# A change to a kernel

A Trainium2 kernel in raw Bass. Each change is traced through the code before it is run; then its result is given, and at the end why.

## The inputs

From the reference program:

~~~python
kernel_name = 'mk_vit_tower_cls_d2_tok_img768_r4_66144b'
~~~

The reference program's inputs, by name, type and shape:

~~~text
x: float32 [32, 3, 64, 64]
cls_tok: float32 [1, 1, 192]
L0_tok_W: float32 [192, 768]
L0_tok_b: float32 [192]
L0_attn_w_qkv: float32 [192, 576]
L0_attn_b_qkv: float32 [576]
L0_attn_w_l: float32 [12, 12]
L0_attn_b_l: float32 [12]
L0_attn_w_w: float32 [12, 12]
L0_attn_b_w: float32 [12]
L0_attn_w_proj: float32 [192, 192]
L0_attn_b_proj: float32 [192]
L0_ffn_norm_scale: float32 [192]
L0_ffn_gate_w: float32 [16, 192]
L0_ffn_gate_b: float32 [16]
L0_ffn_mlp1_w: float32 [16, 768, 192]
L0_ffn_mlp1_b: float32 [16, 768]
L0_ffn_mlp2_w: float32 [16, 192, 384]
L0_ffn_mlp2_b: float32 [16, 192]
L1_attn_Wb: float32 [192, 192]
L1_attn_bb: float32 [192]
L1_attn_Wd: float32 [192, 1]
L1_attn_bd: float32 [1]
L1_attn_Wi: float32 [192, 192]
L1_attn_bi: float32 [192]
L1_attn_gamma: float32 [192]
L1_attn_beta: float32 [192]
L1_ffn_router_w: float32 [192, 8]
L1_ffn_wi: float32 [8, 192, 768]
L1_ffn_wo: float32 [8, 768, 192]
~~~

## The kernel

This version passes the check below. Parts that the changes do not touch are left out, as marked.

~~~python
import math
from contextlib import ExitStack
import concourse.bass as bass
from concourse import mybir
F32 = mybir.dt.float32
F32R = mybir.dt.float32r
BF16 = mybir.dt.bfloat16
I32 = mybir.dt.int32
ALU = mybir.AluOpType
ACT = mybir.ActivationFunctionType
AX_X = mybir.AxisListType.X
IMAGES, PATCHES, DIM = 32, 16, 192
SEQ = PATCHES + 1
# ... lines 14 to 16 left out
NTILES = -(-IMAGES // IMG_TILE)
TILE_IMGS = [min(IMG_TILE, IMAGES - IMG_TILE * i) for i in range(NTILES)]
ROWS = [n * SEQ for n in TILE_IMGS]
HALF = TOKENS // 2
KA, KB = 128, DIM - 128
# ... lines 22 to 25 left out
HROWS = HG * SEQ
HD = HG * HDIM
# ... lines 28 to 33 left out
W1C = 768
W2C0, W2C1 = C0 * DIM, C1 * DIM
NBLK = DIM // 3
# ... lines 37 to 42 left out
def layout(blocks):
    at, out = 0, {}
    for name, n in blocks:
        out[name] = (at, n)
        at += n
    return out, at
# ... lines 49 to 55 left out
RW, RW_COLS = layout([
    ("ones", 128), ("bv", DIM), ("bw", HEADS * SEQ), ("b2", DIM)])
def build(nc, xp, tokw, rows, pk1, pk2, w0, w1, out):
    ctx = ExitStack()
    with ctx:
        def sb(name, shape, dt=F32, stack=ctx):
            return stack.enter_context(nc.sbuf_tensor(name, shape, dt))
        def sem(name):
            return ctx.enter_context(nc.semaphore(name))
# ... lines 65 to 72 left out
        mv = sb("mv", [128, NTILES, 2])
        sd = sb("sd", [128, NTILES])
        rstd = sb("rstd", [128, NTILES])
        rstd3 = sb("rstd3", [128, NTILES])
        rms = sb("rms", [128, NTILES])
        rrms = sb("rrms", [128, NTILES])
        gl = sb("gl", [128, NTILES, E0])
        gmax = sb("gmax", [128, NTILES])
        gsum = sb("gsum", [128, NTILES])
        grec = sb("grec", [128, NTILES])
        gexp = sb("gexp", [128, NTILES, E0])
        top8 = sb("top8", [128, NTILES, 8])
        above = sb("above", [128, NTILES, E0])
        equal = sb("equal", [128, NTILES, E0])
        same = [sb(f"same{k}", [128, NTILES, E0]) for k in range(2)]
        count = sb("count", [128, NTILES])
        comb = sb("comb", [128, NTILES, E0])
        eps_t = sb("eps_t", [128, 1])
        eps2_t = sb("eps2_t", [128, 1])
        hpi_t = sb("hpi_t", [128, 1])
        eps_col, half_pi_col = eps_t[:, 0:1], hpi_t[:, 0:1]
        comb_t = sb("comb_t", [16, TOKENS])
        at_row = sb("at_row", [128, TOKENS])
        at_col = sb("at_col", [128, 1])
        later = sb("later", [128, 128], BF16)
        all_ones = sb("all_ones", [128, 128], BF16)
        falling = sb("falling", [128, NTILES, E1])
        falling_in = sb("falling_in", [128, NTILES, E1])
        hot = sb("hot", [128, E1, NTILES], BF16)
        counts = sb("counts", [E1 * NTILES, 128], BF16)
        place = sb("place", [128, NTILES])
        place_i = sb("place_i", [128, NTILES], I32)
        ends = sb("ends", [1, E1 + 1])
        over = sb("over", [1, 4, E1])
        offs = sb("offs", [1, E1 + 2], I32)
# ... lines 108 to 114 stand in the diff
        raw2 = [sb(f"raw2_{k}", [128, W2C1]) for k in range(2)]
        w1_hi = [sb(f"w1_hi{k}", [128, 2 * W1C], F32R) for k in range(2)]
        w1_lo = [sb(f"w1_lo{k}", [128, 2 * W1C], F32R) for k in range(2)]
        early = ExitStack()
        pk1_sb = sb("pk1_sb", [128, PK1_COLS], stack=early)
        xp_sb = sb("xp_sb", [128, PIXC * TOKENS], stack=early)
        tokw_sb = sb("tokw_sb", [128, PIXC + 1, DIM], stack=early)
        q_sb = sb("q_sb", [128, 2, TOKENS], stack=early)
        bv_rows = sb("bv_rows", [128, DIM], stack=early)
        wq_hi = sb("wq_hi", [128, 2, 3 * DIM], F32R, stack=early)
        wq_lo = sb("wq_lo", [128, 2, 3 * DIM], F32R, stack=early)
        k_sb = sb("k_sb", [128, 2, TOKENS], stack=early)
        v_pad = sb("v_pad", [128, NTILES, HEADS, 32], stack=early)
        sco = sb("sco", [128, 4, HALF], stack=early)
        lg = sb("lg", [128, 4, HALF], stack=early)
        prob = sb("prob", [128, 4, HALF], stack=early)
        smax = sb("smax", [128, 4, IMAGES // 2], stack=early)
        ssum = sb("ssum", [128, 4, IMAGES // 2], stack=early)
        srec = sb("srec", [128, 4, IMAGES // 2], stack=early)
        lmix = sb("lmix", [128, 2, HG * 2, SEQ], stack=early)
        wmix = sb("wmix", [128, 2, HG * 2, SEQ], stack=early)
        abd = [sb(f"abd{k}", [128, HEADS, TILE], stack=early) for k in range(3)]
        qd = sb("qd", [128, 2, IMAGES, HROWS], stack=early)
        early.close()
        scan = ExitStack()
        bvec = sb("bvec", [128, 3, HALF], stack=scan)
        bsq = sb("bsq", [128, 3, HALF], stack=scan)
        bun = sb("bun", [128, 3, HALF], stack=scan)
        qv = sb("qv", [128, 3, HALF], stack=scan)
        dq = sb("dq", [128, 3, HALF], stack=scan)
        wq = sb("wq", [128, 3, HALF], stack=scan)
        qq = sb("qq", [128, 3, HALF], stack=scan)
        qx = sb("qx", [128, 3, HALF], stack=scan)
        dec = sb("dec", [128, HALF], stack=scan)
# ... lines 149 to 180 left out
        ps = ctx.enter_context(nc.psum_tensor("ps", [128, 8, 512], F32))
# ... lines 182 to 194 left out
        def tile_cols(i):
            return slice(TILE * i, TILE * i + ROWS[i])
        tokw_in, rows_in, pk1_in, pk2_in, ident_in = (sem(n) for n in ("tokw_in", "rows_in", "pk1_in", "pk2_in", "ident_in"))
        xp_in = [sem(f"xp_in{i}") for i in range(NTILES)]
        cleared = sem("cleared")
        tok_mm, dve_step = sem("tok_mm"), sem("dve_step")
        ln = [dict(mean=sem(f"ln{k}_mean"), sd=sem(f"ln{k}_sd"), xn=sem(f"ln{k}_xn")) for k in range(5)]
        tr = [dict(mm=sem(f"tr{k}_mm"), act=sem(f"tr{k}_act"), dve=sem(f"tr{k}_dve")) for k in range(5)]
        qk_mm, q_ready, k_ready, v_mm, v_ready = (sem(n) for n in ("qk_mm", "q_ready", "k_ready", "v_mm", "v_ready"))
        qd_ready, sc_mm, sco_ready, mixes_ready, lg_mm, lg_ready = (sem(n) for n in (
            "qd_ready", "sc_mm", "sco_ready", "mixes_ready", "lg_mm", "lg_ready"))
        lg_shift, exp_ready, prob_ready = (sem(n) for n in ("lg_shift", "exp_ready", "prob_ready"))
        mix_mm, abd_ready, abd_act, proj_mm = (
            sem(n) for n in ("mix_mm", "abd_ready", "abd_act", "proj_mm"))
        rms_sd, rms_rs, scaled_ready, t_ready = (sem(n) for n in ("rms_sd", "rms_rs", "scaled_ready", "t_ready"))
        wq_split, p2_split, v_out, qkv_in, bv_in = (sem(n) for n in ("wq_split", "p2_split", "v_out", "qkv_in", "bv_in"))
        rt = [dict(mm=sem(f"rt{k}_mm"), shift=sem(f"rt{k}_shift"), exp=sem(f"rt{k}_exp")) for k in range(2)]
        comb_ready = sem("comb_ready")
        b1_ready, hx_ready, hb_ready = (sem(n) for n in ("b1_ready", "hx_ready", "hb_ready"))
        ct_mm, ct_ready, acc_ready, ot_mm = (sem(n) for n in ("ct_mm", "ct_ready", "acc_ready", "ot_mm"))
        comb_out, bc_mm = sem("comb_out"), sem("bc_mm")
        comb_in = [sem(f"comb_in{k}") for k in range(3)]
        moe = [dict(raw1=[sem(f"m{k}_raw1_{j}") for j in range(2)], raw2=[sem(f"m{k}_raw2_{j}") for j in range(2)],
                    **{n: sem(f"m{k}_{n}") for n in names})
               for k, names in enumerate((
                   ("w1_hi", "w1_lo", "w2_hi", "w2_lo", "up", "gact", "lin", "scaled", "clamp", "aval", "hid_hi", "hid_lo", "down"),
                   ("w1_hi", "w1_lo", "w2_hi", "w2_lo", "up", "hid_hi", "hid_lo", "down", "y_act", "y_dve")))]
        wall_mm, bvec_ready, dec_ready, inj_ready = (sem(n) for n in ("wall_mm", "bvec_ready", "dec_ready", "inj_ready"))
        nsq_ready, norm_ready, ang_ready, sin_ready = (
            sem(n) for n in ("nsq_ready", "norm_ready", "ang_ready", "sin_ready"))
        scan_step = [sem(f"scan_step{k}") for k in range(2)]
        base2_ready, hz_act, hz_dve, ht_mm, ht_ready = (
            sem(n) for n in ("base2_ready", "hz_act", "hz_dve", "ht_mm", "ht_ready"))
        cat_hi, cat_lo, hot_ready, count_mm, count_out, place_mm, pick_ready, sort_mm, xs_act, xs_dve = (
            sem(n) for n in ("cat_hi", "cat_lo", "hot_ready", "count_mm", "count_out", "place_mm", "pick_ready", "sort_mm",
# ... lines 230 to 235 stand in the diff
        UP_BANKS = (0, 1, 2, 6)
        Y_BANKS = ((4, 5), (3, 7))
        FINAL_BANKS = (0, 1, 2, 6, 3)
        ACC_BANKS = (0, 1, 2, 3)
        OUT_BANKS = (4, 5, 6, 7, 0)
        QUARTERS = (0, 2, 1, 3)
        CLEARED = 12
        SCORE_BANKS = (5, 6, 7, 0)
        MIXED_BANKS = (1, 2, 3, 4)
        HEADS_BANKS = (5, 6, 7, 3, 4)
        ATTEND_BANKS = (0, 1, 2, 3, 4)
        PROJ_BANKS = (5, 6, 7, 0, 1)
        TURN_BANKS = {0: (0, 1, 2, 3, 4), 2: (2, 3, 4, 5, 6), 3: (1, 2, 3, 4, 5), 4: (5, 6, 7, 0, 1)}
        QKV_AT = slice(PK1["wqkv_a"][0], PK1["wqkv_b"][0] + 3 * DIM)
        QKV_TAIL = slice(PK1["wqkv_b"][0], QKV_AT.stop)
        SPLIT2_TAIL = slice(PK2["wall_b"][0], PK2_COLS)
        GATE_MAX = LIMIT / (1.0 + math.exp(-1.702 * LIMIT))
        LAYERS = [
            dict(E=E0, C=C0, W2=W2C0, dram=w0, s=moe[0]),
            dict(E=E1, C=C1, W2=W2C1, dram=w1, s=moe[1]),
        ]
        def periods(eng, n_experts, period, ahead=2):
            period(0, 0, 0, 0, True, True)
            period(1, 1, 0, 1, True, True)
            with eng.Fori(0, n_experts // 2 - 2) as i:
                period(2 * i + 2, 0, i + 1, 2, True, True)
                period(2 * i + 3, 1, i + 1, 2, True, True)
            period(n_experts - 2, 0, n_experts // 2 - 1, 2, True, ahead == 1)
            period(n_experts - 1, 1, n_experts // 2 - 1, 2, True, False)
            period(n_experts, 0, n_experts // 2, 2, False, False)
        block = ctx.enter_context(nc.Block())
        @block.sync
        def _(sp):
            sp.dma_start(tokw_sb[:], tokw.rearrange("p (c d) -> p c d", d=DIM)).then_inc(tokw_in, 16)
            for i in range(NTILES):
                cols = slice(PIXC * TILE * i, PIXC * (TILE * i + ROWS[i]))
                sp.dma_start(xp_sb[:, cols], xp[:, cols]).then_inc(xp_in[i], 16)
            sp.dma_start(pk1_sb[:, QKV_AT.start:QKV_TAIL.start], pk1[:, QKV_AT.start:QKV_TAIL.start]).then_inc(qkv_in, 16)
            for half in (slice(0, KB), slice(KB, 128)):
                sp.dma_start(pk1_sb[half, QKV_TAIL], pk1[0:KB, QKV_TAIL]).then_inc(qkv_in, 16)
            sp.dma_start(pk1_sb[:, QKV_AT.stop:PK1_COLS], pk1[:, QKV_AT.stop:PK1_COLS]).then_inc(pk1_in, 16)
            sp.dma_start(bv_rows[:], rows[0:1, RW["bv"][0]:RW["bv"][0] + DIM].partition_broadcast(128)).then_inc(bv_in, 16)
            sp.dma_start(rows_sb[:], rows).then_inc(rows_in, 16)
            sp.dma_start(wmix[HROWS:HROWS + 1, 0].rearrange("p g n -> p (g n)"),
                         rows[0:1, RW["bw"][0]:RW["bw"][0] + HEADS * SEQ]).then_inc(rows_in, 16)
            sp.dma_start(pk2_sb[:, 0:SPLIT2_TAIL.start], pk2[:, 0:SPLIT2_TAIL.start]).then_inc(pk2_in, 16)
            for half in (slice(0, KB), slice(KB, 128)):
                sp.dma_start(pk2_sb[half, SPLIT2_TAIL], pk2[0:KB, SPLIT2_TAIL]).then_inc(pk2_in, 16)
            def load1(layer, dram, e, k):
                sp.dma_start(raw1[k][:], dram[bass.ds(e, 1), :, 0:2 * W1C].rearrange("a p c -> (a p) c"))\
                  .then_inc(layer["s"]["raw1"][k], 16)
            def load2(layer, dram, e, k):
                n = layer["W2"]
                sp.dma_start(raw2[k][:, 0:n], dram[bass.ds(e, 1), :, 2 * W1C:2 * W1C + n].rearrange("a p c -> (a p) c"))\
                  .then_inc(layer["s"]["raw2"][k], 16)
            for n, layer in enumerate(LAYERS):
                s = layer["s"]
                for k in range(2):
                    if n:
                        sp.wait_ge(LAYERS[0]["s"]["w1_hi"], 2 * (E0 - 1 + k))
                        sp.wait_ge(LAYERS[0]["s"]["w1_lo"], 2 * (E0 - 1 + k))
# ... lines 297 to 301 left out
                if n == 0:
                    with sp.Fori(0, E0 // 2 - 1) as i:
                        for k in range(2):
                            sp.wait_ge(s["w1_hi"], 4 * i + 2 * k + 2)
                            sp.wait_ge(s["w1_lo"], 4 * i + 2 * k + 2)
# ... lines 307 to 310 left out
            for b in range(2, BLOCKS):
# ... lines 312 to 315 left out
                sp.wait_ge(s["w1_hi"], 2 * b - 2)
                sp.wait_ge(s["w1_lo"], 2 * b - 2)
# ... lines 318 to 323 left out
        def _(act):
# ... lines 325 to 331 left out
            def high_turned(k, i):
                act.wait_ge(tr[k]["mm"], i + 1)
                act.activation(xs[:, :, tile_cols(i)], ps[:, TURN_BANKS[k][i], 0:256].rearrange("p (c t) -> p c t", c=2)
                               [:, :, 0:ROWS[i]], ACT.Copy).then_inc(tr[k]["act"], 1)
            def split_w1(layer, e, k, pair, reused):
                s = layer["s"]
                act.wait_ge(s["raw1"][k], 16 * pair + 16)
                if reused:
                    act.wait_ge(s["up"], 6 * e - 6)
                for a in (0, W1C):
                    act.activation(w1_hi[k][:, a:a + W1C], raw1[k][:, a:a + W1C], ACT.Copy).then_inc(s["w1_hi"], 1)
# ... lines 343 to 349 left out
            act.activation(wq_hi[:].rearrange("p c n -> p (c n)"), pk1_sb[:, QKV_AT], ACT.Copy).then_inc(wq_split, 1)
# ... lines 351 to 359 left out
            for i, r in enumerate(ROWS):
                act.wait_ge(v_mm, i + 1)
                act.activation(v_pad[0:r, i].rearrange("p (q o) (k d) -> p q (o k) d", o=2, k=2)[:, :, 0:4:3, :],
                               ps[0:r, i, 0:DIM].rearrange("p (q o d) -> p q o d", o=2, d=HDIM), ACT.Copy).then_inc(v_out, 1)
            split_w1(LAYERS[0], 0, 0, 0, False)
            split_w1(LAYERS[0], 1, 1, 0, False)
            def scores_out(n):
                act.wait_ge(sc_mm, n + 1)
                act.activation(sco[0:HROWS, QUARTERS[n], :], ps[0:HROWS, SCORE_BANKS[n], 0:HALF], ACT.Copy)\
                   .then_inc(sco_ready, 1)
            def mixed_out(n):
                act.wait_ge(lg_mm, n + 1)
                at = QUARTERS[n]
                act.activation(lg[0:HROWS, at, :], ps[0:HROWS, MIXED_BANKS[n], 0:HALF], ACT.Identity,
                               bias=p1("bl")[0:HROWS, at // 2:at // 2 + 1]).then_inc(lg_ready, 1)
# ... lines 375 to 377 left out
            def spread(i):
                r, ni = ROWS[i], TILE_IMGS[i]
                act.wait_ge(mix_mm, i + 1)
                if i >= 3:
                    act.wait_ge(tr[1]["mm"], i - 2)
                for b in range(ni):
                    ins = act.activation(abd[i % 3][0:r, :, b * SEQ:(b + 1) * SEQ],
                                         ps[0:r, HEADS_BANKS[i], 0:HEADS * SEQ].rearrange("p (g n) -> p g n", n=SEQ),
                                         ACT.Copy, scale=p1("mask", r)[:, b:b + 1])
                ins.then_inc(abd_act, 1)
            def attended_out(i):
                act.wait_ge(tr[1]["mm"], i + 1)
                act.activation(xt[:, 0, tile_cols(i)], ps[:, ATTEND_BANKS[i], 0:ROWS[i]], ACT.Copy).then_inc(tr[1]["act"], 1)
# ... lines 391 to 398 left out
            act.activation(p2_hi[:], pk2_sb[:, PK2["wall_a"][0]:PK2_COLS], ACT.Copy).then_inc(p2_split, 1)
            scores_out(3)
            mixed_out(2)
            mixed_out(3)
            exp_scores(2)
            exp_scores(3)
            spread(1)
            attended_out(0)
            attended_out(1)
            spread(3)
            attended_out(2)
            def rms_root(i):
                r = ROWS[i]
                act.wait_ge(ln[1]["mean"], i + 1)
                act.activation(rms[0:r, i:i + 1], mv[0:r, i, 1:2], ACT.Sqrt, scale=1.0 + EPS, bias=eps2_t[0:r, :])\
                   .then_inc(rms_sd, 1)
            def rms_scaled(i):
                r = ROWS[i]
                act.wait_ge(rms_rs, i + 1)
                act.wait_ge(scaled_ready, i + 1)
                act.activation(xw[0:r, i, :], xw[0:r, i, :], ACT.Copy, scale=rrms[0:r, i:i + 1]).then_inc(t_ready, 1)
            attended_out(3)
            rms_root(0)
            attended_out(4)
            rms_scaled(0)
            rms_root(1)
            rms_scaled(1)
            rms_root(2)
            high_turned(2, 0)
            rms_scaled(2)
            rms_root(3)
            high_turned(2, 1)
            rms_scaled(3)
            rms_root(4)
            high_turned(2, 2)
            rms_scaled(4)
            high_turned(2, 3)
# ... lines 436 to 441 stand in the diff
            def period0(p, k, pair, age, has_up, has_next):
                layer, s = LAYERS[0], moe[0]
                def gated(c):
                    act.wait_ge(s["up"], 6 * p + 2 * c + 1)
                    if age:
                        act.wait_ge(s["aval"], C0 * p - C0 + c + 1)
                    act.activation(gact[:, c, :].rearrange("p (a b) -> p a b", a=2), ps[:, 4:6, 0:HALF],
                                   ACT.Gelu_apprx_sigmoid, bias=b1x[:, bass.ds(6 * p + c, 1)]).then_inc(s["gact"], 1)
                def linear(c, e, old):
                    act.wait_ge(s["up"], 6 * e + 2 * c + 2)
                    if old:
                        act.wait_ge(s["hid_lo"], C0 * e - C0 + c + 1)
                    act.activation(lin[:, c, :].rearrange("p (a b) -> p a b", a=2), ps[:, 6:8, 0:HALF],
                                   ACT.Identity, bias=b1x[:, bass.ds(6 * e + 3 + c, 1)]).then_inc(s["lin"], 1)
                def high(c, e, old):
                    act.wait_ge(s["aval"], C0 * e + c + 1)
                    if old:
                        act.wait_ge(s["down"], 6 * e - 6 + 2 * c + 2)
                    act.activation(hid_hi[0][:, c, :], lin[:, c, :], ACT.Copy).then_inc(s["hid_hi"], 1)
                def split_w1_half(a):
                    n = moe[0 if has_next else 1]
                    act.wait_ge(n["raw1"][1 - k], 16 * (pair + k) + 16 if has_next else 16)
                    act.wait_ge(s["up"], 6 * p)
                    act.activation(w1_hi[1 - k][:, a:a + W1C], raw1[1 - k][:, a:a + W1C], ACT.Copy).then_inc(n["w1_hi"], 1)
                def split_w2_whole():
                    act.wait_ge(s["raw2"][k], 16 * pair + 16)
                    if age > 1:
                        act.wait_ge(s["down"], 6 * p - 6)
                    act.activation(w2_hi[k][:, 0:2 * W2C0].rearrange("p (c d) -> p c d", c=C0)[:, :, 0:DIM],
                                   raw2[k][:, 0:W2C0].rearrange("p (c d) -> p c d", d=DIM), ACT.Copy).then_inc(s["w2_hi"], 1)
                if age:
                    linear(2, p - 1, age > 1)
                    high(1, p - 1, age > 1)
                if has_up:
                    gated(0)
# ... lines 477 to 481 left out
                if not has_up:
                    split_w1_half(0)
                    split_w1_half(W1C)
                if has_up:
                    gated(1)
                    if age:
                        split_w1_half(W1C)
# ... lines 489 to 500 left out
            act.activation(acc[:, 0, :].rearrange("p (a b) -> p a b", a=2), ps[:, 0:2, 0:HALF], ACT.Copy).then_inc(acc_ready, 1)
# ... lines 502 to 536 left out
            for c in range(3):
                act.activation(hz[0:64, c, 0:HALF].rearrange(halves, t=SEQ),
                               hs[0:64, :, c, :].rearrange("p t b -> p b t"), ACT.Copy).then_inc(hz_act, 1)
            for i, r in enumerate(ROWS):
                act.wait_ge(ht_mm, i + 1)
                act.activation(xw[0:r, i, :].rearrange("p (b c) -> p c b", c=3),
                               ps[0:r, i, 0:DIM].rearrange("p (c b) -> p c b", c=3), ACT.Copy).then_inc(ht_ready, 1)
# ... lines 544 to 551 left out
            for i, r in enumerate(ROWS):
                act.wait_ge(ln[4]["xn"], i + 1)
                act.activation(xcat[0:r, i, 0:DIM], xn[0:r, i, :], ACT.Copy).then_inc(cat_hi, 1)
            exps(1, E1)
            act.wait_ge(count_mm, 1)
            act.activation(counts[:], ps[0:E1 * NTILES, COUNT_BANK, 0:128], ACT.Copy).then_inc(count_out, 1)
            def sorted_out(half, c):
                act.wait_ge(sort_mm, half + 1)
                act.activation(xsrt[:, c, half * HALF:(half + 1) * HALF], ps[:, SORT_BANKS[half][c], 0:HALF], ACT.Copy)\
# ... lines 561 to 564 left out
            def relu(b, j):
                s, n = moe[1], C1 * b + j
                act.wait_ge(s["up"], n + 1)
# ... lines 568 to 571 left out
            def split_w1_half(b, n):
                s, k, a = moe[1], b % 2, n * W1C
                act.wait_ge(s["raw1"][k], 16 * (b // 2) + 16)
                act.wait_ge(s["up"], C1 * b - C1)
                act.activation(w1_hi[k][:, a:a + W1C], raw1[k][:, a:a + W1C], ACT.Copy).then_inc(s["w1_hi"], 1)
            def split_w2_half(b, n):
                s, k, c = moe[1], b % 2, slice(3 * n, 3 * n + 3)
# ... lines 579 to 581 left out
                act.activation(w2_hi[k][:].rearrange("p (c d) -> p c d", c=C1)[:, c, 0:DIM],
                               raw2[k][:].rearrange("p (c d) -> p c d", d=DIM)[:, c, :], ACT.Copy).then_inc(s["w2_hi"], 1)
            def y_out(b):
# ... lines 585 to 589 left out
                act.activation(ysrt[:, 0, bass.ds(to, HALF)], ps[:, Y_BANKS[b % 2][0], 0:HALF], ACT.Copy).then_inc(s["y_act"], 1)
# ... lines 591 to 610 left out
        def _(pool):
# ... lines 612 to 632 left out
            def low_w1(layer, e, k, pair, reused):
                s = layer["s"]
                if reused:
                    pool.wait_ge(s["up"], 6 * e - 6)
                for n, a in enumerate((0, W1C)):
                    pool.wait_ge(s["w1_hi"], 2 * e + n + 1)
                    pool.tensor_tensor(w1_lo[k][:, a:a + W1C], raw1[k][:, a:a + W1C], w1_hi[k][:, a:a + W1C].bitcast(F32),
                                       ALU.subtract).then_inc(s["w1_lo"], 1)
            pool.wait_ge(pk1_in, 16)
            pool.wait_ge(ln[0]["xn"], NTILES)
            for i, r in enumerate(ROWS):
                pool.tensor_tensor(h[0:r, i, 0:DIM], h[0:r, i, 0:DIM], p1("bp", r), ALU.add).then_inc(hb_ready, 1)
            pool.wait_ge(bv_in, 16)
            for i, r in enumerate(ROWS):
# ... lines 647 to 657 left out
            for n, (a, b) in enumerate(((1, 2), (2, 4), (4, E0))):
# ... lines 659 to 661 left out
            for i, r in enumerate(ROWS):
                pool.tensor_tensor(h[0:r, i, 0:DIM], h[0:r, i, 0:DIM], xn[0:r, i, :], ALU.add).then_inc(hx_ready, 1)
            pool.wait_ge(tr[3]["mm"], NTILES)
# ... lines 665 to 667 left out
            for i, r in enumerate(ROWS):
# ... lines 669 to 672 left out
            for i, r in enumerate(ROWS):
# ... lines 674 to 680 left out
            for c, m in enumerate(SORTED):
# ... lines 682 to 685 left out
        def _(dve):
            own = [0]
            def mark(ins):
                own[0] += 1
                ins.then_inc(dve_step, 1)
            def then(ins):
                mark(ins)
# ... lines 693 to 704 left out
            def low_turned(k, i):
                r, bank, cols = ROWS[i], TURN_BANKS[k][i], tile_cols(i)
                dve.wait_ge(tr[k]["act"], i + 1)
                dve.tensor_tensor(xa_lo[:, cols], ps[:, bank, 0:r], xs[:, 0, cols].bitcast(F32), ALU.subtract)\
                   .then_inc(tr[k]["dve"], 1)
                dve.tensor_tensor(xs[64:128, 1, cols], ps[64:128, bank, 128:128 + r], xs[64:128, 1, cols].bitcast(F32),
                                  ALU.subtract).then_inc(tr[k]["dve"], 1)
# ... lines 712 to 722 left out
            def router():
# ... lines 724 to 732 left out
                def logits():
                    dve.wait_ge(s["mm"], NTILES)
                    bank = ps[:, 3, 0:NTILES * E].rearrange("p (t e) -> p t e", e=E)
                    for tiles, m in ((slice(0, 4), TILE), (slice(4, 5), ROWS[4])):
# ... lines 737 to 791 left out
            def shift(n):
                at = QUARTERS[n]
                x = lg[0:HROWS, at, :].rearrange("p (b m) -> p b m", m=SEQ)
                dve.wait_ge(lg_ready, n + 1)
                then(dve.tensor_reduce(smax[0:HROWS, at, :], x, AX_X, ALU.max))
                dve.tensor_tensor(x, x, smax[0:HROWS, at, :].unsqueeze(2).to_broadcast(by_image), ALU.subtract)\
                   .then_inc(lg_shift, 1)
            def normalize_probs(n):
                at = QUARTERS[n]
                y = prob[0:HROWS, at, :].rearrange("p (b m) -> p b m", m=SEQ)
                dve.wait_ge(exp_ready, n + 1)
                then(dve.tensor_reduce(ssum[0:HROWS, at, :], y, AX_X, ALU.add))
                then(dve.reciprocal(srec[0:HROWS, at, :], ssum[0:HROWS, at, :]))
                dve.tensor_tensor(y, y, srec[0:HROWS, at, :].unsqueeze(2).to_broadcast(by_image), ALU.mult)\
                   .then_inc(prob_ready, 1)
            def spread(i):
                r, ni = ROWS[i], TILE_IMGS[i]
                dve.wait_ge(mix_mm, i + 1)
                if i >= 3:
                    dve.wait_ge(tr[1]["mm"], i - 2)
# ... lines 812 to 817 left out
            def attended_out(i):
                dve.wait_ge(tr[1]["act"], i + 1)
                dve.tensor_copy(xt[0:KB, 1, tile_cols(i)], ps[0:KB, ATTEND_BANKS[i], 128:128 + ROWS[i]]).then_inc(tr[1]["dve"], 1)
# ... lines 821 to 869 left out
            def residual_norm():
                dve.wait_ge(ln[1]["sd"], 1)
                then(dve.reciprocal(rstd[:], sd[:]))
                for i, r in enumerate(ROWS):
# ... lines 874 to 881 left out
            def period0(p, k, pair, age, has_up, has_next):
# ... lines 883 to 906 left out
                def low_w1_half(n):
                    a, to = n * W1C, moe[0 if has_next else 1]
                    dve.wait_ge(s["up"], 6 * p)
                    dve.wait_ge(to["w1_hi"], (2 * p + 2 if has_next else 2 * (1 - k)) + n + 1)
                    dve.tensor_tensor(w1_lo[1 - k][:, a:a + W1C], raw1[1 - k][:, a:a + W1C],
                                      w1_hi[1 - k][:, a:a + W1C].bitcast(F32), ALU.subtract).then_inc(to["w1_lo"], 1)
                def low_w2_whole(e, b):
                    parts = w2_hi[b][:, 0:2 * W2C0].rearrange("p (c d) -> p c d", c=C0)
                    raw = raw2[b][:, 0:W2C0].rearrange("p (c d) -> p c d", d=DIM)
                    dve.wait_ge(s["w2_hi"], e + 1)
                    dve.tensor_tensor(parts[:, :, DIM:256], raw[:, :, KA:DIM], parts[:, :, KA:DIM].bitcast(F32), ALU.subtract)\
                       .then_inc(s["w2_lo"], 1)
                    dve.tensor_tensor(parts[:, :, 256:384], raw[:, :, 0:KA], parts[:, :, 0:KA].bitcast(F32), ALU.subtract)\
# ... lines 920 to 1016 left out
            for o, (a, b) in enumerate(((1, 2), (2, 0), (0, 1))):
# ... lines 1018 to 1024 left out
            for t in range(1, SEQ):
                for chain in range(2):
                    im = slice(chain * QI, (chain + 1) * QI)
# ... lines 1028 to 1031 left out
                for chain in range(2):
                    im = slice(chain * QI, (chain + 1) * QI)
# ... lines 1034 to 1042 left out
            for i, r in enumerate(ROWS):
# ... lines 1044 to 1056 left out
            for i, r in enumerate(ROWS):
                dve.wait_ge(cat_hi, i + 1)
                for to, of in ((slice(DIM, DIM + KB), slice(KA, DIM)), (slice(DIM + KB, 2 * DIM), slice(0, KA))):
# ... lines 1060 to 1079 left out
            for half in range(2):
                for i, r in enumerate(ROWS):
                    cols = slice(half * HALF, (half + 1) * HALF)
# ... lines 1083 to 1109 left out
            def low(b, j):
                s, n, k = moe[1], C1 * b + j, b % 2
                cols = slice(j * HALF, (j + 1) * HALF)
# ... lines 1113 to 1118 left out
            def low_w2_half(b, n):
                s, k, c = moe[1], b % 2, slice(3 * n, 3 * n + 3)
                parts = w2_hi[k][:].rearrange("p (c d) -> p c d", c=C1)[:, c, :]
                raw = raw2[k][:].rearrange("p (c d) -> p c d", d=DIM)[:, c, :]
                dve.wait_ge(s["w2_hi"], 2 * b + n + 1)
                dve.tensor_tensor(parts[:, :, DIM:256], raw[:, :, KA:DIM], parts[:, :, KA:DIM].bitcast(F32), ALU.subtract)\
                   .then_inc(s["w2_lo"], 1)
                dve.tensor_tensor(parts[:, :, 256:384], raw[:, :, 0:KA], parts[:, :, 0:KA].bitcast(F32), ALU.subtract)\
# ... lines 1127 to 1134 left out
            def low_w1_half(b, n):
                s, k, a = moe[1], b % 2, n * W1C
                dve.wait_ge(s["up"], C1 * b - C1)
                dve.wait_ge(s["w1_hi"], 2 * b + n + 1)
                dve.tensor_tensor(w1_lo[k][:, a:a + W1C], raw1[k][:, a:a + W1C], w1_hi[k][:, a:a + W1C].bitcast(F32),
                                  ALU.subtract).then_inc(s["w1_lo"], 1)
# ... lines 1141 to 1164 left out
            for c, m in enumerate(SORTED):
# ... lines 1166 to 1169 left out
        def _(pe):
            def turned(k, src, i):
                r, b = ROWS[i], TURN_BANKS[k][i]
                pe.transpose(ps[:, b, 0:r], src[0:r, i, 0:128], ident[0:r, 0:r])
                pe.transpose(ps[0:KB, b, 128:128 + r], src[0:r, i, 128:DIM], ident[0:r, 0:r])
                pe.matmul(ps[KB:128, b, 128:128 + r], src[0:r, i, 128:DIM], ident[0:r, 0:r], start=True, stop=True,
                          skip_group_check=True).then_inc(tr[k]["mm"], 1)
            def norm_turned(k, t, i):
                pe.wait_ge(ln[k]["xn"], i + 1)
                turned(t, xn, i)
            def x_split(k):
                pe.wait_ge(tr[k]["act"], NTILES)
                pe.wait_ge(tr[k]["dve"], 2 * NTILES)
            def group(dst, pairs):
                for n, (a, b) in enumerate(pairs):
                    ins = pe.matmul(dst, a, b, start=(n == 0), stop=(n == len(pairs) - 1), skip_group_check=True)
                return ins
            def embed(i):
                r, a = ROWS[i], PIXC * TILE * i
                pe.wait_ge(xp_in[i], 16)
                group(ps[0:r, i, 0:DIM], [(xp_sb[:, a + c * r:a + (c + 1) * r], tokw_sb[:, c, :]) for c in range(PIXC)])\
                    .then_inc(tok_mm, 1)
            pe.wait_ge(tokw_in, 16)
            embed(0)
            embed(1)
            embed(2)
            pe.wait_ge(ident_in, 16)
            norm_turned(0, 0, 0)
            embed(3)
            norm_turned(0, 0, 1)
            embed(4)
            norm_turned(0, 0, 2)
            norm_turned(0, 0, 3)
            norm_turned(0, 0, 4)
            x_split(0)
# ... lines 1205 to 1215 stand in the diff
                w = slice(w0_, w0_ + HD)
                by_halves([ps[0:HD, 2 * n + hh, 0:HALF] for hh in range(2)],
                          products(wq_hi[:, 0, w], wq_hi[:, 1, w], wq_lo[:, 0, w], wq_lo[:, 1, w])).then_inc(qk_mm, 1)
            for i, r in enumerate(ROWS):
                pe.wait_ge(q_ready, (1, 1, 1, 1, 2)[i])
                pe.wait_ge(k_ready, (0, 0, 1, 1, 1)[i]) if i >= 2 else None
                w = slice(2 * DIM, 3 * DIM)
                group(ps[0:r, i, 0:DIM], [(x[:, tile_cols(i)], v) for v, x in products(
                    wq_hi[:, 0, w], wq_hi[:, 1, w], wq_lo[:, 0, w], wq_lo[:, 1, w])]).then_inc(v_mm, 1)
            pe.wait_ge(k_ready, 2)
            pe.wait_ge(q_ready, 2)
            def scores(n):
                hf, ih = QUARTERS[n] // 2, QUARTERS[n] % 2
                pe.wait_ge(qd_ready, (hf + 1) * HG)
                if n == 3:
                    pe.wait_ge(v_out, 1)
                for b in range(IMAGES // 2):
                    img = ih * (IMAGES // 2) + b
                    ins = pe.matmul(ps[0:HROWS, SCORE_BANKS[n], b * SEQ:(b + 1) * SEQ], qd[0:HD, hf, img, :],
                                    k_sb[0:HD, hf, img * SEQ:(img + 1) * SEQ], start=True, stop=True, skip_group_check=True)
                ins.then_inc(sc_mm, 1)
            def mix_scores(n):
                gh, ih = QUARTERS[n] // 2, QUARTERS[n] % 2
                pe.wait_ge(mixes_ready, 1)
                pe.wait_ge(sco_ready, 2 * ih + 2)
                pe.wait_ge(v_out, NTILES)
                group(ps[0:HROWS, MIXED_BANKS[n], 0:HALF], [
                    (lmix[0:HROWS, hf, gh * HG:(gh + 1) * HG].rearrange("p g n -> p (g n)"), sco[0:HROWS, 2 * hf + ih, :])
                    for hf in range(2)]).then_inc(lg_mm, 1)
            scores(0)
            scores(1)
            scores(2)
            mix_scores(0)
            mix_scores(1)
            scores(3)
            def mix(i):
# ... lines 1252 to 1254 left out
                for hf, K in ((0, HROWS + 1), (1, HROWS)):
                    both = prob[0:K, 2 * hf:2 * hf + 2, :].rearrange("p a b -> p (a b)")
                    pairs.append((both[:, tile_cols(i)], wmix[0:K, hf].rearrange("p g n -> p (g n)")))
                group(ps[0:r, HEADS_BANKS[i], 0:HEADS * SEQ], pairs).then_inc(mix_mm, 1)
            def attend(i):
# ... lines 1260 to 1264 left out
                for q in range(HEADS // 2):
                    at, c = 32 * (q % 4), 128 * (q // 4)
                    ins = group(ps[at:at + 32, ATTEND_BANKS[i], c:c + r],
                                [(v_pad[0:r, i, g, :], abd[i % 3][0:r, g, 0:r]) for g in (2 * q, 2 * q + 1)])
                ins.then_inc(tr[1]["mm"], 1)
            def project(i):
                r = ROWS[i]
                pe.wait_ge(tr[1]["act"], i + 1)
                pe.wait_ge(tr[1]["dve"], i + 1)
                group(ps[0:r, PROJ_BANKS[i], 0:DIM], [
                    (xt[0:KA, 0, tile_cols(i)], p1("wp_a")),
                    (xt[0:KB, 1, tile_cols(i)], p1("wp_b", KB))]).then_inc(proj_mm, 1)
            def rms_turned(i):
                pe.wait_ge(t_ready, i + 1)
                turned(2, xw, i)
            pe.wait_ge(mixes_ready, 2)
            pe.wait_ge(rows_in, 32)
            pe.wait_ge(cleared, CLEARED)
            mix(0)
            mix_scores(2)
            mix_scores(3)
            pe.wait_ge(v_ready, NTILES)
            mix(1)
            attend(0)
            attend(1)
            mix(2)
            mix(3)
            mix(4)
            attend(2)
            project(0)
            project(1)
            attend(3)
            project(2)
            attend(4)
            project(3)
            project(4)
            for i in range(NTILES):
                rms_turned(i)
            x_split(2)
            pe.wait_ge(p2_split, 2)
            def route(name, n, bank, done):
                for i, r in enumerate(ROWS):
                    group(ps[0:r, bank, i * n:(i + 1) * n], [(x[:, tile_cols(i)], w) for w, x in products(*p2_parts(name))])\
                        .then_inc(done, 1)
            route("gate", E0, 3, rt[0]["mm"])
# ... lines 1310 to 1322 stand in the diff
                w = w2_hi[k][:, c * 2 * DIM:(c + 1) * 2 * DIM]
                main, tail, low = w[:, 0:128], w[:, 128:256], w[:, 256:384]
                begin, end = first and c == 0, last and c == C0 - 1
                hi, lo = hid_hi[0][:, c, cols], hid_lo[0][:, c, cols]
                pe.wait_ge(s["w2_hi"], e + 1)
                pe.wait_ge(s["hid_hi"], C0 * e + c + 1)
                pe.matmul(ps[:, ACC_BANKS[hh], 0:HALF], main, hi, start=begin, stop=False, skip_group_check=True)
                pe.wait_ge(s["w2_lo"], 2 * e + 2)
                pe.matmul(ps[:, ACC_BANKS[hh], 0:HALF], low, hi, start=False, stop=False, skip_group_check=True)
                pe.matmul(ps[:, ACC_BANKS[2 + hh], 0:HALF], tail, hi, start=begin, stop=False, skip_group_check=True)
                pe.wait_ge(s["hid_lo"], C0 * e + c + 1)
                pe.matmul(ps[:, ACC_BANKS[hh], 0:HALF], main, lo, start=False, stop=end, skip_group_check=True)
                pe.matmul(ps[:, ACC_BANKS[2 + hh], 0:HALF], tail, lo, start=False, stop=end, skip_group_check=True)\
                  .then_inc(s["down"], 1)
            def combine_rows():
                pe.wait_ge(comb_ready, 1)
                for i, r in enumerate(ROWS):
                    b, c = (0, 128 * i) if i < 4 else (1, 0)
                    pe.transpose(ps[0:E0, b, c:c + r], comb[0:r, i, :], ident[0:r, 0:r]).then_inc(ct_mm, 1)
            def broadcast_first():
                pe.wait_ge(ct_ready, 2)
                for hh in range(2):
                    ins = pe.matmul(ps[:, 2 + hh, 0:HALF], rw("ones"), comb_t[0:1, hh * HALF:(hh + 1) * HALF], start=True,
                                    stop=True, skip_group_check=True)
                ins.then_inc(bc_mm, 1)
            def period0(p, k, pair, age, has_up, has_next):
                s = moe[0]
                if has_up:
                    pe.wait_ge(s["w1_hi"], 2 * p + 2)
                    pe.wait_ge(s["w1_lo"], 2 * p + 2)
                for j in range(6):
                    if has_up:
                        up0(p, k, j, age)
                    if age == 1 and j == 0:
                        pe.wait_ge(s["scaled"], C0)
                    if age:
                        down0(p - 1, 1 - k, j, age == 1, not has_up)
                    if age == 0 and j == 3:
# ... lines 1361 to 1366 stand in the diff
                at = ps[0:r, OUT_BANKS[i], :]
                pe.matmul(at[:, 0:DIM], comb_t[:, tile_cols(i)], rw("b2", E0), start=True, stop=False, skip_group_check=True)
                pe.matmul(at[:, 0:KA], acc[:, 0, tile_cols(i)], ident[:], start=False, stop=False, skip_group_check=True)
                pe.matmul(at[:, KA:DIM], acc[:, 1, tile_cols(i)], p2("sel"), start=False, stop=True, skip_group_check=True)\
                  .then_inc(ot_mm, 1)
            for i in range(NTILES):
                norm_turned(2, 3, i)
            x_split(3)
            hi_a, hi_b, lo_a, lo_b = p2_parts("wall")
            for n in range(4):
                w = slice(2 * n * NBLK, min(2 * n + 2, 7) * NBLK)
                dsts = [ps[0:128, 2 * n + hh, 0:HALF] if n < 3 else ps[0:64, 6 + hh, 0:HALF] for hh in range(2)]
                by_halves(dsts, products(hi_a[:, w], hi_b[:, w], lo_a[:, w], lo_b[:, w])).then_inc(wall_mm, 1)
            pe.wait_ge(hz_act, 3)
            pe.wait_ge(hz_dve, 3)
            pe.wait_ge(hx_ready, NTILES + 1)
            pe.wait_ge(inj_ready, 6)
            for i, r in enumerate(ROWS):
                a, b = tile_cols(i).start, tile_cols(i).stop
                for c in range(3):
                    at = ps[0:r, i, c * NBLK:(c + 1) * NBLK]
                    if b <= HALF:
                        ins = pe.transpose(at, hz[0:64, c, a:b], ident[0:64, 0:64])
                    elif a >= HALF:
                        ins = pe.transpose(at, hz[64:128, c, a:b], ident[64:128, 64:128])
                    else:
                        ins = pe.matmul(at, hz[:, c, a:b], p2("sel"), start=True, stop=True, skip_group_check=True)
                ins.then_inc(ht_mm, 1)
            for i in range(NTILES):
                norm_turned(4, 4, i)
            x_split(4)
            route("rout", E1, 6, rt[1]["mm"])
            slots = E1 * NTILES
            flat = hot[0:TILE].rearrange("p e t -> p (e t)")
            pe.wait_ge(hot_ready, 1)
            pe.matmul(ps[0:slots, COUNT_BANK, 0:128], flat, all_ones[0:TILE, :], start=True, stop=True, skip_group_check=True)\
              .then_inc(count_mm, 1)
            pe.matmul(ps[0:128, PLACE_BANK, 0:slots], later[0:TILE, :], flat, start=True, stop=False, skip_group_check=True)
            pe.wait_ge(count_out, 1)
            pe.matmul(ps[0:128, PLACE_BANK, 0:slots], counts[:], later[0:slots, 0:slots], start=False, stop=True,
                      skip_group_check=True).then_inc(place_mm, 1)
            def sort(half):
                for i, r in enumerate(ROWS):
# ... lines 1410 to 1412 left out
                    for c in range(3):
                        ins = pe.matmul(ps[:, SORT_BANKS[half][c], 0:HALF], xcat[0:r, i, 128 * c:128 * c + 128],
                                        pick[0:r, i, half * HALF:(half + 1) * HALF], start=(i == 0), stop=(i == NTILES - 1),
                                        skip_group_check=True)
                ins.then_inc(sort_mm, 1)
            sort(0)
            sort(1)
            def up1(b, j, at):
                s, n, k = moe[1], C1 * b + j, b % 2
                x = [xsrt[:, c, at] for c in range(3)]
                hi, lo = w1_hi[k], w1_lo[k]
                pa, pb = slice(j * 128, j * 128 + 128), slice(W1C + j * 128, W1C + j * 128 + 128)
                if n >= 4:
                    pe.wait_ge(s["hid_lo"], n - 3)
                group(ps[:, UP_BANKS[n % 4], 0:HALF], [(hi[:, pa], x[0]), (hi[:, pb], x[1]), (hi[:, pa], x[2]), (lo[:, pa], x[0]),
                                                       (lo[:, pb], x[1])]).then_inc(s["up"], 1)
            def down1(b, c):
                s, k = moe[1], b % 2
                main_at, tail_at = (ps[:, at, 0:HALF] for at in Y_BANKS[k])
# ... lines 1432 to 1441 left out
                pe.matmul(main_at, main, hi, start=begin, stop=False, skip_group_check=True)
                pe.matmul(main_at, low, hi, start=False, stop=False, skip_group_check=True)
                pe.matmul(tail_at, tail, hi, start=begin, stop=False, skip_group_check=True)
                pe.wait_ge(s["hid_lo"], C1 * b + c + 1)
                pe.matmul(main_at, main, lo, start=False, stop=end, skip_group_check=True)
                pe.matmul(tail_at, tail, lo, start=False, stop=end, skip_group_check=True).then_inc(s["down"], 1)
# ... lines 1448 to 1450 left out
            window = slice(0, HALF)
            for p in range(BLOCKS + 1):
# ... lines 1453 to 1455 left out
                if p < BLOCKS:
                    pe.wait_ge(moe[1]["w1_hi"], 2 * p + 2)
                    pe.wait_ge(moe[1]["w1_lo"], 2 * p + 2)
# ... lines 1459 to 1469 left out
            for c, m in enumerate(SORTED):
                cols = slice(128 * c, 128 * c + m)
                pe.transpose(ps[0:m, FINAL_BANKS[c], 0:128], ysrt[:, 0, cols], ident[:])
                pe.matmul(ps[0:m, FINAL_BANKS[c], 128:DIM], ysrt[:, 1, cols], p2("sel"), start=True, stop=True, skip_group_check=True)\
                  .then_inc(ot_mm, 1)
def lay_out(a):
    import numpy as np
    def ab(w):
        second = np.zeros((128, w.shape[1]), w.dtype)
        second[0:KB] = w[KA:DIM]
# ... lines 1480 to 1482 left out
    def pack(where, cols, parts, n=128):
        out = np.zeros((n, cols), np.float32)
        for name, (at, width) in where.items():
            p = parts[name]
            out[0:p.shape[0], at:at + width] = p
# ... lines 1488 to 1492 left out
    xp = np.concatenate([cols[:, :, TILE * i:TILE * i + r].reshape(128, PIXC * r) for i, r in enumerate(ROWS)], axis=1)
# ... lines 1494 to 1499 left out
    rows = pack(RW, RW_COLS, {
# ... lines 1501 to 1505 left out
    at = np.arange(HROWS)
    pk1 = pack(PK1, PK1_COLS, {
# ... lines 1508 to 1511 left out
        "delta": (at[:, None] % SEQ == np.arange(SEQ)).astype(np.float32),
# ... lines 1513 to 1537 left out
    return {"xp": xp, "tokw": tokw, "rows": rows, "pk1": pk1, "pk2": pk2, "w0": w0, "w1": w1}
# ... lines 1539 to 1552 left out
~~~

## The check

Each version is built for the chip and then run in the instruction-level simulator with its race detector on. The run must end, and the outputs must be finite and agree with the reference within bounds. A version can fail by a data race, a semaphore race, a deadlock, NaN or inf, wrong values, a read of memory that it has not written, or a refusal by the build. The simulator fills memory that was never written with NaN and refuses most reads of bytes that still belong to an earlier tile.

## Change 1, to the kernel above

~~~diff
--- before.py
+++ after.py
@@ -108,7 +108,9 @@
         b1x = sb("b1x", [128, E0 * 6])
         xs = sb("xs", [128, 2, TOKENS], F32R)
         xa_lo = sb("xa_lo", [128, TOKENS], F32R)
+        xb_copy = sb("xb_copy", [128, HALF], F32R)
         xa_hi, xb_hl = xs[:, 0, :], xs[:, 1, :]
+        xb_hi2 = xb_copy[KB:128, :]
         p2_hi = sb("p2_hi", [128, SPLIT2], F32R)
         p2_lo = sb("p2_lo", [128, SPLIT2], F32R)
         raw1 = [sb(f"raw1_{k}", [128, 2 * W1C]) for k in range(2)]
@@ -230,6 +232,7 @@
                              "xs_act", "xs_dve"))
         offs_ready, row_ready, rows_out, hs_in, o_ready, pool_step = (
             sem(n) for n in ("offs_ready", "row_ready", "rows_out", "hs_in", "o_ready", "pool_step"))
+        xb_again = sem("xb_again")
         stored = sem("stored")
         SORT_BANKS = ((0, 1, 2), (3, 4, 5))
         COUNT_BANK, PLACE_BANK = 3, 7
@@ -436,6 +439,11 @@
             act.wait_ge(ln[1]["mean"], NTILES)
             act.activation(sd[:], mv[:, :, 1], ACT.Sqrt, bias=eps_col).then_inc(ln[1]["sd"], 1)
             high_turned(2, 4)
+            for i in range(2, NTILES):
+                a, b = max(tile_cols(i).start, HALF), tile_cols(i).stop
+                at = 128 + a - tile_cols(i).start
+                act.activation(xb_hi2[:, a - HALF:b - HALF], ps[KB:128, TURN_BANKS[2][i], at:at + b - a], ACT.Copy)\
+                   .then_inc(xb_again, 1)
             def exps(k, E):
                 act.wait_ge(rt[k]["shift"], 1)
                 act.activation((comb if k else gexp)[:, :, 0:E], gexp[:, :, 0:E], ACT.Exp).then_inc(rt[k]["exp"], 1)
@@ -1205,11 +1213,11 @@
             pe.wait_ge(wq_split, 2)
             def products(hi_a, hi_b, lo_a, lo_b):
                 return [(hi_a, xa_hi), (hi_b, xb_hl), (hi_a, xa_lo), (lo_a, xa_hi), (lo_b, xb_hl)]
-            def by_halves(dsts, parts):
+            def by_halves(dsts, parts, whole=True):
                 for n, (w, x) in enumerate(parts):
                     for hh in range(2):
-                        ins = pe.matmul(dsts[hh], w, x[:, hh * HALF:(hh + 1) * HALF], start=(n == 0), stop=(n == len(parts) - 1),
-                                        skip_group_check=True)
+                        ins = pe.matmul(dsts[hh], w, x[:, hh * HALF:(hh + 1) * HALF], start=(n == 0),
+                                        stop=(whole and n == len(parts) - 1), skip_group_check=True)
                 return ins
             for n, (c, which) in enumerate(((0, 0), (0, 1), (1, 0), (1, 1))):
                 w0_ = which * DIM + c * HD
@@ -1310,13 +1318,19 @@
             def w1_products(hi, lo, col):
                 a, b = slice(col, col + 128), slice(W1C + col, W1C + col + 128)
                 return products(hi[:, a], hi[:, b], lo[:, a], lo[:, b])
+            def tails_by_rows(dsts, w):
+                for hh, x in enumerate((xb_hl[0:KB, 0:HALF], xb_hi2)):
+                    rows = slice(KB * hh, KB * hh + KB)
+                    ins = pe.matmul(dsts[hh], w[rows], x, start=False, stop=True, skip_group_check=True)
+                return ins
             def up0(p, k, j, age):
                 s = moe[0]
                 if age or j > 1:
                     pe.wait_ge(s["lin" if j % 2 else "gact"], C0 * p + j // 2)
                 col = (j // 2 + C0 * (j % 2)) * 128
-                by_halves([ps[:, 4 + 2 * (j % 2) + hh, 0:HALF] for hh in range(2)], w1_products(w1_hi[k], w1_lo[k], col))\
-                    .then_inc(s["up"], 1)
+                dsts = [ps[:, 4 + 2 * (j % 2) + hh, 0:HALF] for hh in range(2)]
+                by_halves(dsts, w1_products(w1_hi[k], w1_lo[k], col)[0:4], False)
+                tails_by_rows(dsts, w1_lo[k][:, W1C + col:W1C + col + 128]).then_inc(s["up"], 1)
             def down0(e, k, j, first, last):
                 s, c, hh = moe[0], j // 2, j % 2
                 cols = slice(hh * HALF, (hh + 1) * HALF)
@@ -1361,6 +1375,7 @@
                         combine_rows()
                     if age == 0 and j == 4:
                         broadcast_first()
+            pe.wait_ge(xb_again, NTILES - 2)
             periods(pe, E0, period0, 1)
             pe.wait_ge(acc_ready, 2)
             for i, r in enumerate(ROWS):
~~~

### Trace

1. The hunks in order.
 - SBUF: `xb_copy` [128, HALF] F32R is added. `xb_hi2` is its partitions KB:128.
 - One semaphore, `xb_again`, is added.
 - ACT: after `high_turned(2, 4)`, three Copy activations (i = 2, 3, 4) read `ps[KB:128, TURN_BANKS[2][i], ...]`, write `xb_hi2` and increment `xb_again`.
 - PE: `by_halves` takes `whole=True`, which gates `stop`.
 - PE: `tails_by_rows` is new. `up0` issues four products through `by_halves` and the fifth through row-split matmuls, and `s["up"]` moves to the last of them.
 - PE: `pe.wait_ge(xb_again, NTILES - 2)` is placed before `periods(pe, E0, period0, 1)`.

2. Sizes. SEQ = 17 and TOKENS = 544, so HALF = 272. `slice(0, 4), TILE` and `slice(4, 5), ROWS[4]` give five tiles. IMG_TILE = 7 gives TILE = 119 and ROWS = 119 four times, then 68. DIM = 192, so KB = 64. `xb_copy` adds 272 * 4 = 1088 bytes per partition. Several allocations are left out, so the total cannot be formed, and the growth is small.

3. Do the copies cover all 272 columns of `xb_hi2`?
 - i = 2: tile columns 238..357, a = 272, b = 357, at = 128 + 34 = 162. It reads 162:247 and writes 0:85.
 - i = 3: columns 357..476, at = 128. It reads 128:247 and writes 85:204.
 - i = 4: columns 476..544, at = 128. It reads 128:196 and writes 204:272.
 The coverage is complete. The source columns lie inside 128:128+r, which `turned` writes on partitions 64:128 with its third matmul. No unwritten bytes are read.

4. Are the values right? `turned` puts the tail of x, transposed, on partitions 0:64 and again on 64:128. `high_turned` rounds both to F32R in `xs`. `low_turned` then replaces `xs[64:128, 1, cols]` with the residual. `xb_hl` is therefore high on 0:64 and low on 64:128. The new copy keeps the high part on 64:128, rounded by the F32R output. The old fifth product was lo_b times (high + low). The new one is lo_b times high for each half, which drops only a low-by-low term. Half 1 needs the weight tail on rows 64:128, and `(hi_b, xb_hl)` already relies on that duplicate to carry x low. The fill of those rows is in left-out lines, but the low half of the existing product has no purpose without it. The values stay close.

5. Are the row-split matmuls legal? For hh = 0, `w[0:64]` meets `xb_hl[0:64, 0:272]`. For hh = 1, `w[64:128]` meets `xb_hi2`, which also starts at partition 64. Both are F32R, with 128 output partitions and 272 columns, inside one bank. The PSUM page of the Trainium skill warns about different row tiles writing one bank together. Here hh = 0 writes bank 4 + 2*(j % 2) and hh = 1 writes the next bank, so the pair is disjoint. The preceding full-height matmuls occupy all row groups, and PE matmuls complete in program order. This closes.

6. Does the accumulation still open and close once? `start=(n == 0)` clears each bank's `has_written` bits on the first product. With `whole=False` none of the four stops, and the tail has `stop=True`. The increment of `up` is on hh = 1, the last matmul issued, so it covers the bank of hh = 0 too. One increment per `up0` remains, and all `6 * p` counts hold. Other `by_halves` callers use the default.

7. Can PE overwrite banks 4, 5 and 6 before the new ACT reads finish? After `x_split(2)`, `route("gate", E0, 3, ...)` writes bank 3 only. `up0` is the next writer of banks 4..7, and it runs inside `periods`, after the wait for 3. ACT gives exactly three increments. The order also covers the SBUF read of `xb_hi2`. ACT needs nothing later from PE to reach them: `high_turned(2, 4)` waits only for tr[2]["mm"] = 5. There is no cycle.

8. Which other engine uses those banks while ACT rereads them? TURN_BANKS[2] = (2, 3, 4, 5, 6), so i = 2, 3, 4 are banks 4, 5, 6. DVE's `low_turned(2, i)` does `dve.wait_ge(tr[k]["act"], i + 1)`, then reads `ps[:, bank, 0:r]` and `ps[64:128, bank, 128:128 + r]`. In the old code that wait put DVE's reads after ACT's only read of the bank. Now ACT returns to it.

9. Trace for bank 6. `high_turned(2, 4)` completes and tr[2]["act"] becomes 5. DVE is released and reads bank 6 twice. ACT proceeds through bank 4 (85 columns), bank 5 (119 columns) and bank 6 (68 columns). Its added loop has no wait at all, and in particular none on tr[2]["dve"]. DVE's reads of bank 6 therefore have no edge before or after ACT's second read of bank 6.

10. Could something indirect order them? The preceding ACT waits, `ln[1]["mean"]` and tr[2]["mm"], come before the increment that releases DVE for tile 4, so neither can imply that DVE finished it. PE's wait for tr[2]["dve"] = 10 lies downstream and feeds nothing back to these ACT reads. For banks 4 and 5 DVE may be finished or still reading, depending on how far it lags.

11. Does read against read matter? The accesses share quadrants 64:95 and 96:127 of bank 6. The PSUM page states that ScalarE and VectorE on one bank and quadrant at once raise PSUM_COLLISION, reads against reads included, even on disjoint columns. The surrounding code respects this: DVE's `attended_out` waits for tr[1]["act"] before it reads other columns of the bank ACT reads, though their destinations in `xt` are disjoint.

12. SBUF races beside this: DVE writes `xs[64:128, 1]`, while the new ACT code reads PSUM and writes `xb_copy`, so there is no overlap.

13. Ranking. Coverage, values, accumulation and the PE side hold. The remaining fault is the unordered pair of PSUM reads, ACT's added copy and DVE's `low_turned(2, 4)` on bank 6, possibly banks 4 and 5 as well. The forecast is a report of a PSUM bank conflict. The remaining doubt is whether the detector goes by missing order or only by actual overlap in time.

Verdict before the run: it fails with a data race (chance of passing: 27 in 100).

### Result

The version failed with a data race.

~~~text
PsumBankConflict: PSUM bank conflict (core 0): Activation READ(ps) and the earlier DVE READ(ps) both use PSUM bank 4, partitions 64-95, and nothing orders them: the earlier instruction is DVE instruction #112 and engine Activation is only synchronized with DVE instructions through #110.
Prior Instruction I-1467 : DVE TensorTensor out=[dt.float32r@xs_set+70414:[[1088, 64], [1, 119]]] in=[dt.float32@ps_set+264320:[[4096, 64], [1, 119]], dt.float32@xs_set+70414:[[1088, 64], [1, 119]]] op=AluOpType.subtract  update:S[tr2_dve]++1
Current Instruction I-331 : ACT Activation out=[dt.float32r@xb_copy_set+17408:[[272, 64], [1, 85]]] in=[dt.float32@ps_set+264354:[[4096, 64], [1, 85]], 0, 1, 0] func=ActivationFunctionType.Copy  update:S[xb_again]++1
~~~

## Trying a fix

Steps 8 to 11 found this fault. Bank 4 is i = 2: DVE #112 is the second read of `low_turned(2, 2)`, the copy starts 34 columns later, and Activation knows DVE only through #110. Each copy needs tr[2]["dve"] at 2 * i + 2, covering banks 5 and 6 too.

~~~diff
--- before.py
+++ after.py
@@ -443,4 +443,5 @@
                 a, b = max(tile_cols(i).start, HALF), tile_cols(i).stop
                 at = 128 + a - tile_cols(i).start
+                act.wait_ge(tr[2]["dve"], 2 * i + 2)
                 act.activation(xb_hi2[:, a - HALF:b - HALF], ps[KB:128, TURN_BANKS[2][i], at:at + b - a], ACT.Copy)\
                    .then_inc(xb_again, 1)
~~~

The waits for 6, 8 and 10 put both DVE reads of each tile before the matching ACT copy; `x_split(2)` confirms the total of 10. A cycle would need DVE to want a later ACT result before `low_turned(2, 4)`; its call site is left out, but PE needs that result before the router, so a cycle is unlikely. PE still waits for three copies before `periods`. The duplicate weight rows, partly in left-out lines, are a small remaining risk. Chance of passing: 88 in 100.

The patched version passed the check.

The run confirms that waits for 6, 8 and 10 order the three copies in the simulator; the patched version was not run on a chip. This cures the fault and adds no more order than needed, since both DVE reads of a tile touch the bank and partitions that ACT rereads. ACT gives up running each copy beside DVE's reads of the same tile; it may still run beside DVE's reads of another tile's bank. That no cycle forms rested on a left-out call site, a guess that the pass bears out.

## Why change 1 failed

The deciding rule is in the PSUM page of the Trainium skill and in the message: two engines on one bank and quadrant need an order, reads against reads included.

Before the change, ACT read each turned bank once, ahead of DVE, so `dve.wait_ge(tr[k]["act"], i + 1)` alone protected the pair.

By the PSUM page, an actual overlap on a chip raises PSUM_COLLISION and mostly returns wrong data. On a chip. Whether these reads overlap in time there is not run.

The trace in hindsight. Steps 8 to 11 decided it, and they hold. Step 9 worked bank 6, and steps 10 and 13 left banks 4 and 5 as possible; the report falls on the first copy in the loop. The doubt in step 13, whether missing order alone is enough, is settled: the message says "nothing orders them". Step 4 rested on left-out weight packing, step 2 on the left-out IMG_TILE and space total; the message's 119 columns agree with the TILE of step 2, and the patched version's pass of the check, build and run, shows that the space and the values hold there.

To carry over. When an engine gets a second read of a PSUM bank that it has already handed to another engine, check that something, such as a wait on that other engine's completion count, orders the second read against that engine's accesses to the same bank and quadrant, even if both only read.
